# A change to a kernel

A Trainium2 kernel in raw Bass. Each change is traced through the code before it is run; then its result is given, and at the end why.

## The inputs

From the reference program:

~~~python
kernel_name = 'mk_gnn_ffn_d1_gnn_r8_d37eb0'
~~~

The reference program's inputs, by name, type and shape:

~~~text
x: float32 [6250, 256]
src: int32 [100000]
dst: int32 [100000]
L0_gnn_W1: float32 [512, 256]
L0_gnn_g1: float32 [512]
L0_gnn_b1: float32 [512]
L0_gnn_W2: float32 [256, 512]
L0_gnn_g2: float32 [256]
L0_gnn_b2: float32 [256]
L0_ffn_W1: float32 [256, 1024]
L0_ffn_b1: float32 [1024]
L0_ffn_Wg: float32 [1024, 8]
L0_ffn_bg: float32 [8]
L0_ffn_Wd: float32 [8, 1024, 256]
L0_ffn_bd: float32 [8, 256]
~~~

## The kernel

This version passes the check below. Parts that the changes do not touch are left out, as marked.

~~~python
from contextlib import ExitStack
import concourse.bass as bass
from concourse import mybir
F32, F16, I32, F32R = mybir.dt.float32, mybir.dt.float16, mybir.dt.int32, mybir.dt.float32r
I16, U8 = mybir.dt.int16, mybir.dt.uint8
ACT = mybir.ActivationFunctionType
ALU = mybir.AluOpType
AX = mybir.AxisListType
P = 128
N, C, IC, HID, NEXP, NE = 6250, 256, 512, 1024, 8, 100000
EPS = 1e-5
NT = -(-N // P)
NP_ = NT * P
LAST = N - (NT - 1) * P
KC, KI, KH = C // P, IC // P, HID // P
WIN = 5
# ... lines 17 to 22 left out
NADJ = max(DENSE)
NG = NT - DENSE[0]
NBUILT = NT - NADJ
HALF = 64
WJ = -(-HALF // WIN)
WP = NADJ * P // HALF
# ... lines 29 to 56 left out
NABS = KH * NEXP // 2
NITEM = NABS + XITEMS + W1ITEMS + WDITEMS
RAWR, PARTR = 4, 3
def gnn_ffn_kernel(nc, x, src, dst, w1t, g1, b1, w2t, g2, b2, fw1, fb1, fwg, fbg, fwd, fbd, out, upto=99):
    with ExitStack() as ctx:
        m = Names()
        m.sem = lambda name: ctx.enter_context(nc.semaphore(name))
# ... lines 64 to 80 left out
        m.at = at
        m.r1, m.r2, m.r3, m.r4, m.r5 = R1, R2, R3, R4, R5
# ... lines 83 to 94 left out
        m.ring_at = m.ff_at + 36864
        assert m.ring_at + 24576 <= R5 + 2 * WJ * WP * 4
        m.rows = at("rows", m.rows_at, [P, NT, RW], F32)
        m.w1 = at("fw1_parts", m.ff_at, [P, W1ITEMS, 2, 512], F16)
        m.end = END
        take = Place(m, R5)
# ... lines 101 to 105 left out
        m.id32 = small("id32", [P], F32)
# ... lines 107 to 143 left out
        m.ps = ctx.enter_context(nc.psum_tensor("ps", [P, 8, 512], F32))
        m.src_pad = nc.dram_tensor("src_pad", [EPAD], I32, kind="Internal").ap()
        m.dst_pad = nc.dram_tensor("dst_pad", [EPAD], I32, kind="Internal").ap()
        m.packed = nc.dram_tensor("packed", [EPAD], I32, kind="Internal").ap()
        m.edge_rows = nc.dram_tensor("edge_rows", [NROWS, P], I32, kind="Internal").ap()
        m.xn_dram = nc.dram_tensor("xn_dram", [NP_, 2 * C], F16, kind="Internal").ap()
        m.w1_dram = nc.dram_tensor("w1_dram", [W1ITEMS, P, 2 * 512], F16, kind="Internal").ap()
        m.wd_dram = nc.dram_tensor("wd_dram", [WDITEMS, P, 2 * 512], F16, kind="Internal").ap()
# ... lines 152 to 162 left out
        lead = prepare(nc, m, args)
# ... lines 164 to 179 left out
        self.m, self.next = m, start
# ... lines 181 to 196 left out
        last = dve.scalar_tensor_tensor(y, t, 1.5, y, ALU.add, ALU.mult)
# ... lines 198 to 202 left out
def prepare(nc, m, a):
    HP = EROWS
    NH = EW // P
# ... lines 206 to 212 left out
    at = lambda name, off, shape, dt: m.at(name, off, shape, dt)
# ... lines 214 to 218 left out
    take = Place(m, m.r3 + 37632)
# ... lines 220 to 224 left out
    take = Place(m, m.work)
    nodes, nodes16 = take("nodes", [P, NT], F32), take("nodes16", [P, NT], F32)
    rowf, rowi = take("nrowf", [P, NT], F32), take("nrowi", [P, NT], I32)
    cnt, first = take("cnt", [P, NT], F32), take("first", [P, NT + 1], F32)
    tri, ones16, hist = take("tri", [P, P], F16), take("ones16", [P, P], F16), take("hist", [P, NT], F16)
    step, lastrow = take("step", [P, P], F32), take("lastrow", [1, P], F32)
# ... lines 231 to 243 left out
    S = m.short_sem
    s_pad, s_dst, s_src, s_low, s_words, s_packed, s_rows, s_kept = (S("a_" + n) for n in ("pad", "dst", "src", "low", "words", "packed", "rows", "kept"))
# ... lines 246 to 260 left out
    def sync(sp):
        for pad, src, sem in ((dst_i, a.dst, s_dst), (src_i, a.src, s_src)):
            sp.dma_start(pad[0:FULL, :], src[0:FULL * EW].rearrange("(p n) -> p n", n=EW)).then_inc(sem, 16)
        sp.wait_ge(s_pad, 2)
        for pad, src, sem in ((dst_i, a.dst, s_dst), (src_i, a.src, s_src)):
            sp.dma_start(pad[FULL:FULL + 1, :], src[FULL * EW:(FULL + 1) * EW].rearrange("(p n) -> p n", n=EW)).then_inc(sem, 16)
            sp.dma_start(pad[FULL + 1:FULL + 2, 0:NE - (FULL + 1) * EW],
                         src[(FULL + 1) * EW:NE].rearrange("(p n) -> p n", p=1)).then_inc(sem, 16)
        sp.wait_ge(s_words, 2)
        sp.dma_start(m.packed.rearrange("(p n) -> p n", n=EW), words[:, :]).then_inc(s_packed, 16)
        sp.wait_ge(s_packed, 16)
        sp.wait_ge(s_xa, 16 * 3)
        sp.wait_ge(s_xb, 16 * 4)
        sp.dma_start(m.edge_rows, bass.AP(m.packed.tensor, 0, [[ROW, NROWS], [1, P]])).then_inc(s_rows, 16)
        sp.dma_start(m.dst_pad.rearrange("(p n) -> p n", n=EW), dst_i[:, :]).then_inc(s_kept, 16)
        sp.dma_start(m.src_pad.rearrange("(p n) -> p n", n=EW), src_i[:, :]).then_inc(s_kept, 16)
        scales[0](nc, sp)
        with nc.allow_non_contiguous_dma("batch norm's parameters to partitions"):
            for to, par in ((m.bn_g1, a.g1), (m.bn_b1, a.b1), (m.bn_g2, a.g2), (m.bn_b2, a.b2)):
                sp.dma_start(to[:, :], par.rearrange("(f p) -> p f", p=P)).then_inc(s_par, 16)
        for t0, t1 in STORES:
            sp.wait_ge(s_lo, t1)
            store_table(sp, m, m.table1, t0, t1, s_out)
        sp.wait_ge(s_par, 64)
        sp.wait_ge(s_kept, 32)
    def scalar(act):
        act.wait_ge(s_dst, 48)
        act.wait_ge(s_src, 48)
        for i in range(6):
            if i == 2:
                act.wait_ge(s_packed, 16)
            act.dma_start(m.x[:, 8 * i:8 * i + 8, :], a.x[1024 * i:1024 * (i + 1), :].rearrange("(t p) c -> p t c", p=P)
                          ).then_inc(s_xa if i < 3 else s_xb, 16)
        act.wait_ge(s_xtail, 1)
        act.dma_start(m.x[:LAST, NT - 1, :], a.x[(NT - 1) * P:N, :]).then_inc(s_xb, 16)
        act.wait_ge(s_shift, 1)
        for i in range(NT):
            act.activation(m.x[:, i, :], m.x[:, i, :], ACT.Identity, bias=shift[:, i:i + 1], scale=m.rstd[:, i:i + 1]).then_inc(s_xn, 1)
        act.wait_ge(s_edges, 16 * WJ)
        act.activation(lowf[:, :, :], bytes_of(edges[:, :, :])[:, :, :, 0], ACT.Copy).then_inc(s_lowf, 1)
        for b in range(NB):
            n = min(8, 2 * WJ - 8 * b)
            act.wait_ge(s_keyt, b + 1)
            act.activation(flat[:, 8 * b:8 * b + n, :], m.ps[:, KBANK[b], 0:n * WP].rearrange("e (k p) -> e k p", p=WP), ACT.Copy).then_inc(s_keys, 1)
        for n in range(BEFORE):
            keep_built(act, m, n)
        act.wait_ge(s_bs, 1)
        act.activation(m.bstart[:, :], m.ps[:, 6, 0:NT + 1], ACT.Copy).then_inc(s_bs, 1)
        act.wait_ge(s_xn, NT)
        act.wait_ge(s_kept, 32)
        act.wait_ge(scales[4], 1)
        act.wait_ge(s_scale, 1)
        for i in range(NT):
            act.activation(m.table1[:, i, :C], m.x[:, i, :], ACT.Copy, scale=scale[:, i:i + 1]).then_inc(s_hi, 1)
        act.wait_ge(s_lT, 1)
        act.activation(m.gloc[:, :, :].rearrange("p g j -> p (g j)"), m.ps[:, 5, 0:NL], ACT.Copy).then_inc(s_gl, 1)
        for n in range(BEFORE, GPB):
            keep_built(act, m, n)
# ... lines 319 to 427 left out
    def vector(dve):
# ... lines 429 to 444 left out
        wide = lambda k, n: head_f[:, k, :].unsqueeze(2).to_broadcast([HP, NH, n])
# ... lines 446 to 481 left out
        for s in range(2):
            half = slice(HALF * s, HALF * (s + 1))
# ... lines 484 to 543 left out
    lead = Names()
    lead.sync, lead.scalar, lead.gpsimd, lead.tensor, lead.vector = sync, scalar, gpsimd, tensor, vector
    lead.s_lo = s_lo
# ... lines 547 to 564 left out
    order, at, extra = [], [], list(range(NBUILT, NG))
# ... lines 566 to 580 left out
def window(w):
    half, j = divmod(w, WJ)
    return half, j, min(WIN, HALF - WIN * j)
def aggregate_tensors(m):
    a = Names()
    take = Place(m, m.work)
# ... lines 587 to 589 left out
    take = Place(m, x_at)
# ... lines 591 to 595 left out
    a.at, a.at_i, a.blk_i = take("x_at", [P, 1], F32), take("x_at_i", [1, 1], I32), take("x_blk_i", [1, 1], I32)
    a.cnt, a.cnt_i, a.end = take("x_cnt", [P, NT], F32), take("x_cnt_i", [P, NT], I32), take("x_end", [P, 2, NT], F32)
    a.first, a.sel, a.pick = take("x_first", [P, NT], F32), take("x_sel", [P, NT], F32), take("x_pick", [P, NT], F32)
    a.tmp = m.tmp_d
    a.raw, a.parts, a.xshift = take("cv_raw", [P, RAWR, 512], F32), m.at("cv_parts", m.r5, [P, PARTR, 1024], F16), a.pick
# ... lines 601 to 605 left out
    S = m.sem
# ... lines 607 to 617 left out
def convert(m, a, args):
    parts = lambda n: a.parts[:, (n - NABS) % PARTR, :]
# ... lines 620 to 629 left out
    def load(sp, n):
# ... lines 631 to 636 left out
        if what == "abs":
            k, q = divmod(i, NEXP // 2)
            from_, to = args.fwd[2 * q:2 * q + 2, k * P:(k + 1) * P, :].rearrange("e p c -> p e c"), raw(n).rearrange("p (e c) -> p e c", c=C)
        elif what == "x":
            if i < XITEMS - 1:
                from_, to = args.x[2 * i * P:2 * (i + 1) * P, :].rearrange("(t p) c -> p t c", p=P), raw(n).rearrange("p (t c) -> p t c", c=C)
            else:
                sp.wait_ge(a.s_zero, 2)
                from_, to = args.x[(NT - 1) * P:N, :], raw(n)[:LAST, 0:C]
        elif what == "w1":
            k, half = divmod(i, 2)
            from_, to = args.fw1[k * P:(k + 1) * P, half * 512:(half + 1) * 512], raw(n)
        else:
            e, k = divmod(i, KH // 2)
            from_, to = args.fwd[e, 2 * k * P:2 * (k + 1) * P, :].rearrange("(t p) c -> p t c", p=P), raw(n).rearrange("p (t c) -> p t c", c=C)
        sp.dma_start(to, from_).then_inc(a.s_raw[n % RAWR], 16)
    def store(sp, n):
# ... lines 654 to 657 left out
        if what == "x":
            k = min(2, NT - 2 * i)
            to = m.xn_dram[2 * i * P:(2 * i + k) * P, :].rearrange("(t p) c -> p t c", p=P)
            from_ = parts(n)[:, 0:512 * k].rearrange("p (t c) -> p t c", c=512)
        else:
            to, from_ = (m.w1_dram if what == "w1" else m.wd_dram)[i, :, :], parts(n)
# ... lines 664 to 718 left out
    def first(dve):
        dve.scalar_tensor_tensor(a.xshift[:, :], m.mean[:, :], -1.0, m.rstd[:, :], ALU.mult, ALU.mult).then_inc(a.s_zero, 1)
    return load, store, high, low, first
def one_hots(dve, m, n):
# ... lines 723 to 726 left out
    for i in range(2):
        half, j, _ = window(2 * g + i)
        w = 2 * (k - NBUILT) + half
        dve.tensor_scalar(a.oh_r[:, n % OHR, i, :], m.iota_r[:, :], m.keyrem[:, 1, j, w:w + 1], None, ALU.is_equal)
        last = dve.tensor_scalar(a.oh_k[:, n % OHR, i, :], m.iota_k[:, :], m.keyrem[:, 0, j, w:w + 1], None, ALU.is_equal)
# ... lines 732 to 737 left out
    at = 0
    for i in range(2):
        keys = window(2 * g + i)[2] * NT
        last = pe.matmul(m.ps[:, n % 3, at:at + keys], a.oh_r[:, n % OHR, i, :], a.oh_k[:, n % OHR, i, 0:keys],
                         start=True, stop=True)
        at += keys
    last.then_inc(a.s_build, 1)
def keep_built(act, m, n):
# ... lines 746 to 750 left out
    half, j, first = window(2 * g)
    d0, wide = half * HALF + WIN * j, first + window(2 * g + 1)[2]
# ... lines 753 to 759 left out
def aggregate(nc, m, args, second, table, agg, dis, lead=None):
# ... lines 761 to 779 left out
    def again(eng, before, each, after=None):
# ... lines 781 to 847 left out
    def v_again(dve):
        def before():
# ... lines 850 to 867 left out
            for k in range(6):
                of, to, by = a.end[:, k % 2, :], a.end[:, 1 - k % 2, :], 1 << k
# ... lines 870 to 875 left out
        def each(it):
# ... lines 877 to 975 left out
    def t_again(pe):
        def each(it):
# ... lines 978 to 1034 left out
    def p_again(pool):
        def each(it):
# ... lines 1037 to 1067 left out
    def s_again(sp):
        def each(it):
            sp.wait_ge(a.x_at, it + 1)
            sp.sem_inc(a.x_seen, 1)
            at = sp.value_load(a.at_i[0:1, 0:1], min_val=0, max_val=NE)
            for to, pad in ((a.src, m.src_pad), (a.dst, m.dst_pad)):
                sp.dma_start(to[:, :], pad[bass.ds(at, XT * P)].rearrange("(p j) -> p j", j=XT)).then_inc(a.x_idx, 16)
# ... lines 1075 to 1111 left out
def linear(nc, m, a):
    take = Place(m, m.work)
# ... lines 1114 to 1120 left out
    take = Place(m, m.r4)
# ... lines 1122 to 1125 left out
    S = m.middle_sem
# ... lines 1127 to 1155 left out
    with nc.Block() as block:
# ... lines 1157 to 1167 left out
        def _(pool):
# ... lines 1169 to 1172 left out
            pool.tensor_tensor(w2_lo[:, :, :], raw2[:, :, :], w2_hi[:, :, :].bitcast(F32), ALU.subtract).then_inc(s_w2lo, 1)
            for sem in m.early:
                pool.sem_clear(sem)
# ... lines 1176 to 1178 left out
            def step(i, q, k, n):
                if n is None or n >= HR:
                    pool.wait_ge(s_r, k + 2)
                    pool.wait_ge(s_mm2, i + (1 + 2 - HR))
                else:
                    pool.wait_ge(s_r, n // 2 + 1)
                pool.tensor_copy(four(h_hi, q), h_all[:, :, :, bass.ds(i * P, P)]).then_inc(s_hhi, 1)
            walk2(pool, step)
        @block.vector
        def _(dve):
# ... lines 1189 to 1191 left out
            def w_low(q):
                f0, f1 = HALVES[q]
                dve.wait_ge(s_whi, q + 1)
                dve.tensor_tensor(w_lo[:, :, f0:f1], raw[:, :, f0:f1], w_hi[:, :, f0:f1].bitcast(F32), ALU.subtract).then_inc(s_wlo, 1)
            def low(s, par):
                dve.wait_ge(s_uhi, s + 1)
                dve.tensor_tensor(u_lo[:, par, :, :], m.agg1[:, :, cols1(s)], u_hi[:, par, :, :].bitcast(F32),
                                  ALU.subtract).then_inc(s_ulo, 1)
# ... lines 1200 to 1226 left out
            dve.tensor_tensor(m.aff_b1[:, :], m.bn_b1[:, :], tmp[:, :], ALU.subtract).then_inc(s_aff, 1)
# ... lines 1228 to 1233 left out
            dve.sem_inc(s_tlo, 4)
            def split(i, q, n):
# ... lines 1236 to 1238 left out
                dve.tensor_tensor(four(h_lo, q), h_all[:, :, :, bass.ds(i * P, P)], four(h_hi, q).bitcast(F32), ALU.subtract).then_inc(s_split, 1)
            def table_low(i, bank):
                dve.wait_ge(s_thi, i + 1)
                dve.scalar_tensor_tensor(m.table2[:, bass.ds(i, 1), C:].rearrange("p a c -> p (a c)"), m.ps[:, bank, 0:C],
                                         m.dis2[:, bass.ds(i, 1)], m.table2[:, bass.ds(i, 1), :C].rearrange("p a c -> p (a c)"),
                                         ALU.mult, ALU.subtract).then_inc(s_tlo, 1)
# ... lines 1245 to 1253 left out
        def _(act):
            act.sem_inc(s_h, 4)
            act.wait_ge(s_raw, 16)
            def w_high(q):
                f0, f1 = HALVES[q]
                act.activation(w_hi[:, :, f0:f1], raw[:, :, f0:f1], ACT.Copy).then_inc(s_whi, 1)
            def high(s, par):
                act.wait_ge(s_mm, 2 * s + 2)
                act.activation(u_hi[:, par, :, :], m.agg1[:, :, cols1(s)], ACT.Copy).then_inc(s_uhi, 1)
            def evacuate(s, par):
                for q in range(2):
                    act.wait_ge(s_mm, 2 * s + (q + 1 + 4))
                    act.activation(h_of[q][:, :, cols1(s)], m.ps[:, 4 * par + 2 * q:4 * par + 2 * q + 2, 0:SB], ACT.Copy).then_inc(s_h, 1)
# ... lines 1267 to 1284 left out
            def table_high(i, bank):
                act.wait_ge(s_mm2, i + (1 + 2))
                act.activation(m.table2[:, bass.ds(i, 1), :C].rearrange("p a c -> p (a c)"), m.ps[:, bank, 0:C], ACT.Copy,
                               scale=m.dis2[:, bass.ds(i, 1)]).then_inc(s_thi, 1)
# ... lines 1289 to 1301 left out
        def _(pe):
            pe.sem_inc(s_mm, 4)
# ... lines 1304 to 1325 left out
            pe.sem_inc(s_mm2, 2)
# ... lines 1327 to 1336 left out
def finish_gnn(nc, m, a):
# ... lines 1338 to 1340 left out
    xnr = m.at("xn_ring", m.ring_at + RT * C * 4, [P, RT, 2 * C], F16)
    take = Place(m, m.work)
# ... lines 1343 to 1347 left out
    S = m.sem
    s_ve, s_mh, s_rs, s_aff, s_v, s_sum = (S("g_" + n) for n in ("ve", "mh", "rs", "aff", "v", "sum"))
    s_h, s_x1, s_ve3, s_rs3, s_shift3, s_wg = (S("g_" + n) for n in ("h", "x1", "ve3", "rs3", "shift3", "wg"))
    s_in = [S(f"g_in{q}") for q in range(RG)]
    pairs = [(2 * g, min(2, NT - 2 * g)) for g in range(-(-NT // 2))]
    groups = [(GT * q, min(GT, NT - GT * q)) for q in range(-(-NT // GT))]
    done = [-(-(t0 + k) // 2) for t0, k in groups]
# ... lines 1355 to 1361 stand in the diff
            if t0 + k < NT:
                sp.dma_start(xr[:, at:at + k, :], a.x[t0 * P:(t0 + k) * P, :].rearrange("(t p) c -> p t c", p=P)).then_inc(s_in[q % RG], 16)
            else:
                sp.dma_start(xr[:LAST, at, :], a.x[t0 * P:N, :]).then_inc(s_in[q % RG], 16)
            sp.dma_start(xnr[:, at:at + k, :], m.xn_dram[t0 * P:(t0 + k) * P, :].rearrange("(t p) c -> p t c", p=P)).then_inc(s_in[q % RG], 16)
        for q in range(RG):
            load(q)
# ... lines 1369 to 1374 stand in the diff
        sp.dma_start(m.w1[:, :, :, :].rearrange("p n h c -> p n (h c)"), m.w1_dram.rearrange("n p f -> p n f")).then_inc(gw.s_w1, 16)
        sp.wait_ge(s_h, len(pairs))
    def gpsimd(pool, beside):
        pool.memset(mh[:, :], -0.5).then_inc(s_mh, 1)
        pool.wait_ge(s_mh, 1)
        pool.wait_ge(s_ve, 1)
        pool.tensor_tensor(rs2[:, :], ve2[:, :], mh[:, :KC], ALU.pow).then_inc(s_rs, 1)
        for q, (t0, k) in enumerate(groups):
            t = slice(t0, t0 + k)
            pool.wait_ge(s_ve3, q + 1)
            pool.tensor_tensor(rs3[:, t], ve3[:, t], mh[:, t], ALU.pow).then_inc(s_rs3, 1)
            if q in beside:
                beside[q]()
    def vector(dve, beside):
# ... lines 1389 to 1397 left out
        dve.tensor_tensor(b2[:, :], m.bn_b2[:, :], tmp[:, :], ALU.subtract).then_inc(s_aff, 1)
# ... lines 1399 to 1406 left out
        def stats(g):
# ... lines 1408 to 1410 left out
            for i in range(t0, t0 + k):
                dve.bn_stats(st3[:, i, :], m.rows[:, i, 0:C]).then_inc(s_sum, 1)
            if t0 + k == sum(groups[q]):
                first, n = groups[q]
                t = slice(first, first + n)
                dve.wait_ge(s_sum, first + n)
# ... lines 1417 to 1420 left out
        def logit_weights():
# ... lines 1422 to 1424 left out
            dve.tensor_tensor(gw.wg[:, :, NEXP:], gw.wg_raw[:, :, :], gw.wg[:, :, 0:NEXP], ALU.subtract).then_inc(s_wg, 1)
        def shifts(q):
            first, n = groups[q]
# ... lines 1428 to 1445 left out
    def scalar(act, beside):
        def affine(q):
            t0, k = groups[q]
            for h in range(KC):
                v = m.agg2[:, h, t0 * P:(t0 + k) * P]
                last = act.activation(v, v, ACT.Identity, bias=b2[:, h:h + 1], scale=a2[:, h:h + 1])
            last.then_inc(s_v, 1)
        def normalise(q):
            t0, k = groups[q]
            act.wait_ge(s_shift3, q + 1)
            for i in range(t0, t0 + k):
                act.activation(m.rows[:, i, 0:C], m.rows[:, i, 0:C], ACT.Identity, bias=shift3[:, i:i + 1], scale=rs3[:, i:i + 1]).then_inc(m.s_normed, 1)
        act.wait_ge(s_aff, 1)
        AHEAD = 4
        for q in range(AHEAD):
            affine(q)
        for q in range(len(groups)):
            normalise(q)
            if q in beside:
                beside[q]()
            if q + AHEAD < len(groups):
                affine(q + AHEAD)
    def tensor(pe, beside):
        for g, (t0, k) in enumerate(pairs):
            q = t0 // GT
            if t0 % GT == 0:
                pe.wait_ge(s_in[q % RG], 32 * (q // RG + 1))
            if g >= 4:
                pe.wait_ge(s_x1, g - 3)
            pe.wait_ge(s_v, q + 1)
            for i in range(k):
                acc = m.ps[:, g % 4, i * C:(i + 1) * C]
                for n in range(2):
                    pe.matmul(acc, m.id16[:, :], xnr[:, (t0 + i) % RT, n * C:(n + 1) * C], start=n == 0, stop=False)
                for h in range(KC):
                    last = pe.matmul(acc[:, h * P:(h + 1) * P], m.agg2[:, h, (t0 + i) * P:(t0 + i + 1) * P], m.id32[:, :],
                                     start=False, stop=h == KC - 1)
            last.then_inc(s_h, 1)
            if g in beside:
                beside[g]()
        pe.wait_ge(s_wg, 1)
        pe.wait_ge(gw.s_w1, 16)
        pe.wait_ge(s_x1, len(pairs))
    lead = Names()
    lead.sync, lead.gpsimd, lead.vector, lead.scalar, lead.tensor = sync, gpsimd, vector, scalar, tensor
    return lead
def ffn_bounds(m, a):
    raw = m.at("w1f_abs", m.r1 + 20480, [P, KC, HID], F32)
    take = Place(m, m.r1 + 28672)
    wg_abs, babs = take("wg_abs", [P, KH, NEXP], F32), take("babs", [P, KH], F32)
    S = m.short_sem
# ... lines 1497 to 1521 left out
def ffn_powers(m):
    s_low, s_lowT, s_one, s_G = (m.sem("h_" + n) for n in ("low", "lowT", "one", "G"))
    m.s_powers = m.sem("h_powers")
    asum, rb, prod, low, one, inv = m.pw_asum, m.pw_rb, m.pw_prod, m.pw_low, m.pw_one, m.pw_inv
    def turn(pe):
        pe.wait_ge(s_low, 1)
        pe.transpose(m.ps[:1, 0, 0:P], low[:, :], m.id32[:, :])
        pe.transpose(m.ps[:1, 0, P:2 * P], m.hsum[:, :], m.id32[:, :]).then_inc(s_lowT, 1)
# ... lines 1530 to 1532 left out
    def on_vector(dve, stage):
# ... lines 1534 to 1540 left out
        if stage == 0:
# ... lines 1542 to 1547 left out
            dve.tensor_reduce(low[:, :], prod[:, :], AX.X, ALU.min).then_inc(s_low, 1)
# ... lines 1549 to 1552 left out
        else:
# ... lines 1554 to 1561 left out
            dve.sem_inc(m.s_powers, 1)
# ... lines 1563 to 1567 left out
UB = 4
QT, HFR = 4, 4
# ... lines 1570 to 1572 left out
def hidden_semaphores(m, tag):
    u = Names()
    u.first = 0
    u.tr = m.sem(f"{tag}_tr")
    u.xthi = m.sem(f"{tag}_xthi")
    u.xt = m.sem(f"{tag}_xt")
    u.up = m.sem(f"{tag}_up")
    u.gelu = m.sem(f"{tag}_gelu")
    u.hi = m.sem(f"{tag}_hi")
    u.own = m.sem(f"{tag}_own")
    u.split = m.sem(f"{tag}_split")
    u.done = m.sem(f"{tag}_done")
    return u
def pe_ahead(pe, u):
    pe.sem_inc(u.up, 2 * KH)
    pe.sem_inc(u.done, 2)
def dve_ahead(dve, u):
    dve.sem_inc(u.xt, 1)
    dve.sem_inc(u.split, KH)
def pe_transpose(pe, m, u, i, rows, ntile):
    pe.wait_ge(u.xt, i + (u.first + 1))
# ... lines 1594 to 1596 left out
    last.then_inc(u.tr, 1)
def pe_hidden(pe, m, u, i, par, ntile, between):
    n = ntile * P
    i = i + u.first
    pe.wait_ge(u.xt, i + 2)
    for h in range(KH):
        pe.wait_ge(u.gelu, i * KH + (h + 1))
        half, at = divmod(h * P, 512)
# ... lines 1605 to 1608 left out
        last.then_inc(u.up, 1)
        if h in between:
            between[h]()
def act_xt(act, m, u, i, par, ntile):
    i = i + u.first
    act.wait_ge(u.tr, i + 1)
    act.wait_ge(u.up, i * KH + KH)
    act.activation(m.xt_hi[:, par, :, 0:ntile * P],
                   m.ps[:, TBANK, :].rearrange("p (k n) -> p k n", k=KC)[:, :, 0:ntile * P], ACT.Copy).then_inc(u.xthi, 1)
def act_hidden(act, m, u, i, par, ntile, nxt):
    n = ntile * P
    i = i + u.first
    def high(h):
        if h in DVE_HIGH:
            return
        act.wait_ge(u.gelu, i * KH + (h + 1 + UB))
        act.activation(m.h_hi[:, par, h, 0:n], m.hf[:, h, 0:n], ACT.Copy, scale=m.beta[:, h:h + 1]).then_inc(u.hi, 1)
    for h in range(KH):
        act.wait_ge(u.up, i * KH + (h + 1 + 2 * KH))
# ... lines 1628 to 1637 left out
def dve_xt(dve, m, u, i, par, ntile):
    i = i + u.first
    dve.wait_ge(u.xthi, i + 1)
    dve.tensor_tensor(m.xt_lo[:, par, :, 0:ntile * P],
                      m.ps[:, TBANK, :].rearrange("p (k n) -> p k n", k=KC)[:, :, 0:ntile * P],
                      m.xt_hi[:, par, :, 0:ntile * P], ALU.subtract).then_inc(u.xt, 1)
def dve_hidden(dve, m, u, i, par, ntile, nxt, between={}):
# ... lines 1645 to 1647 left out
    for h in range(KH):
        if h in DVE_HIGH:
            dve.wait_ge(u.gelu, i * KH + (h + 1 + UB))
# ... lines 1651 to 1655 left out
        dve.scalar_tensor_tensor(m.h_lo[:, par, h, 0:n], m.hf[:, h, 0:n], m.beta[:, h:h + 1], m.h_hi[:, par, h, 0:n],
                                 ALU.mult, ALU.subtract).then_inc(u.split, 1)
# ... lines 1658 to 1662 left out
MAXT = 56
assert MAXT * P >= N + NEXP * (P - 1) - P + 1 and REG >= NP_ + P
RW = C + 3
def gate_weights(m):
    g = Names()
    take = Place(m, m.work + 6144)
    g.wg_raw, g.wg = take("wg_raw", [P, KH, NEXP], F32), take("wg", [P, KH, 2 * NEXP], F16)
    g.bg = take("bgB", [P, NEXP], F32)
    g.next = take.next
    g.s_w1, g.s_par = m.sem("i_w1"), m.sem("i_par")
    return g
def gate(nc, m, a, lead):
    rows = m.rows
    wg, bg = m.gw.wg, m.gw.bg
    take = Place(m, m.gw.next)
    tri, ones16 = take("tri", [P, P], F16), take("ones16", [P, P], F16)
    prio, run = take("prio", [P, NEXP], F32), take("run", [P, NEXP], F32)
    lg, mx = take("lg", [P, NT, NEXP], F32), take("mx", [P, QT], F32)
    now = take("now", [P, QT, NEXP], F32)
    sc, best = take("sc", [P, QT, NEXP], F32), take("best", [P, QT], F32)
    oh, ohf = take("oh", [P, 2, QT, NEXP], F16), take("ohf", [P, 2, QT, NEXP], F32)
    rk, slotf, slot = take("rk", [P, QT, NEXP], F32), take("slotf", [P, QT], F32), take("slot", [P, NT], I32)
# ... lines 1685 to 1700 stand in the diff
    (s_const, s_oh, s_rk, s_slot, s_scat,
     s_init, s_choose, s_place, s_lgfree, s_pads, s_stage, s_ex, s_prob, s_store) = (S("i_" + n) for n in (
         "const", "oh", "rk", "slot", "scat",
         "init", "choose", "place", "lgfree", "pads", "stage", "ex", "prob", "store"))
# ... lines 1705 to 1736 stand in the diff
            for e in range(NEXP):
                at = sp.value_load(padi[0:1, e:e + 1], min_val=e * REG, max_val=e * REG + NP_)
                sp.dma_start(m.sorted_rows[bass.ds(at, P), :], prow[:, :]).then_inc(s_padded, 16)
            sp.wait_ge(s_probS, 1)
# ... lines 1741 to 1743 left out
        def _(pool):
            pool.iota(rows[:, :, C].bitcast(I32), [[P, NT]], base=0, channel_multiplier=1).then_inc(s_const, 1)
# ... lines 1746 to 1752 left out
                               base=LAST - 1, pattern=[[0, 1]], channel_multiplier=-1).then_inc(s_const, 1)
            pool.iota(prow[:, C:C + 1].bitcast(I32), [[0, 1]], base=N, channel_multiplier=0).then_inc(s_const, 1)
            pool.iota(prio[:, :], [[-1, NEXP]], base=NEXP, channel_multiplier=0, allow_small_or_imprecise_dtypes=True).then_inc(s_const, 1)
            for t in (run, m.reg_base):
# ... lines 1757 to 1771 stand in the diff
                pool.wait_ge(u.done, i + 1)
                pool.tensor_scalar(h_hi[:, i % 2, h, 0:wide], hf[:, h % HFR, 0:wide], m.beta[:, h:h + 1], None, ALU.mult).then_inc(u.own, 1)
            def scatter(p):
                if not 0 <= p < NPAIR:
                    return
                pool.wait_ge(s_slot, p // 2 + 1)
                for t in range(2 * p, 2 * p + pair_tiles(p)):
# ... lines 1779 to 1793 stand in the diff
        @block.tensor
# ... lines 1795 to 1822 stand in the diff
                    pe.wait_ge(s_lgfree, i + 1)
                for j in range(ntile):
                    for n, h in enumerate((h_hi, h_lo)):
                        for k in range(KH):
# ... lines 1827 to 1829 left out
            def ranks(i, par, ntile, n):
                pe.wait_ge(s_oh, i + 1)
                if n is None or n > 2:
                    pe.wait_ge(s_slot, i)
                for j in range(ntile):
                    pe.matmul(m.ps[:, RB, j * NEXP:(j + 1) * NEXP], tri[:, :], oh[:, par, j, :], start=True, stop=j == 0)
                    for b in range(j):
                        pe.matmul(m.ps[:, RB, j * NEXP:(j + 1) * NEXP], ones16[:, :], oh[:, par, b, :], start=False, stop=b == j - 1)
# ... lines 1838 to 1854 stand in the diff
            for i in range(NQ - 2, NQ):
                ranks(i, i % 2, tiles(i), i)
            pe.wait_ge(s_prob, 1)
            pe.transpose(m.ps[:NT, 3, 0:P], m.probs[:, :], m.id32[:, :]).then_inc(s_probT, 1)
# ... lines 1859 to 1870 stand in the diff
                        return
                    act.wait_ge(u.gelu, i * KH + (h + 1 + UB))
                    act.activation(h_hi[:, par, h, 0:wide], hf[:, h % HFR, 0:wide], ACT.Copy, scale=m.beta[:, h:h + 1]).then_inc(u.hi, 1)
                for h in range(KH):
                    act.wait_ge(u.up, i * KH + (h + 1 + 2 * KH))
                    act.wait_ge(u.split, i * KH + (h + 1))
                    act.activation(hf[:, h % HFR, 0:wide], m.ps[:, h % UB, 0:wide], ACT.Gelu, bias=m.b1f[:, h:h + 1],
                                   scale=m.unscale[:, 0:1]).then_inc(u.gelu, 1)
                    if h == 0:
# ... lines 1880 to 1908 stand in the diff
                    ins.then_inc(s_choose, 1)
                    dve.wait_ge(s_choose, i * 7 + n)
                dve.wait_ge(u.done, i + 3)
                ps = m.ps[:, bank, 0:16 * ntile].rearrange("p (t e) -> p t e", e=16)
                l = now[:, t, :]
                lk(dve.scalar_tensor_tensor(l, ps[:, :, 0:NEXP], m.inv_g[:, 0:1], bg[:, :].unsqueeze(1).to_broadcast([P, ntile, NEXP]), ALU.mult, ALU.add), 1)
                lk(dve.scalar_tensor_tensor(l, ps[:, :, NEXP:], m.inv_g[:, 0:1], l, ALU.mult, ALU.add), 2)
                lk(dve.tensor_reduce(mx[:, t], l, AX.X, ALU.max), 3)
                lk(dve.tensor_tensor(l, l, mx[:, t].unsqueeze(2).to_broadcast([P, ntile, NEXP]), ALU.subtract), 4)
                dve.sem_inc(s_lgfree, 1)
                dve.tensor_copy(lg[:, bass.ds(QT * i, ntile), :], l)
                lk(dve.scalar_tensor_tensor(sc[:, t, :], l, 0.0, prio[:, :].unsqueeze(1).to_broadcast([P, ntile, NEXP]), ALU.is_equal, ALU.mult), 5)
                lk(dve.tensor_reduce(best[:, t], sc[:, t, :], AX.X, ALU.max), 6)
                lk(dve.tensor_tensor(ohf[:, par, t, :], sc[:, t, :], best[:, t].unsqueeze(2).to_broadcast([P, ntile, NEXP]), ALU.is_equal), 7)
# ... lines 1923 to 1925 left out
            def place(dve, i, par, ntile):
                t = slice(0, ntile)
# ... lines 1928 to 1931 left out
                lk(dve.tensor_tensor(rk[:, t, :], m.ps[:, RB, 0:NEXP * ntile].rearrange("p (t e) -> p t e", e=NEXP),
                                     run[:, :].unsqueeze(1).to_broadcast([P, ntile, NEXP]), ALU.add), 1)
                lk(dve.tensor_tensor(rk[:, t, :], rk[:, t, :], ohf[:, par, t, :], ALU.mult), 2)
# ... lines 1935 to 1941 stand in the diff
                    if h in POOL_HIGH:
                        dve.wait_ge(u.own, i * len(POOL_HIGH) + (POOL_HIGH.index(h) + 1))
                    else:
                        highs += 1
# ... lines 1946 to 1962 stand in the diff
                choose(dve, i, i % 2, tiles(i), LB if i < NQ - 1 else LASTB)
                place(dve, i - 1, (i - 1) % 2, tiles(i - 1))
            place(dve, NQ - 1, (NQ - 1) % 2, tiles(NQ - 1))
            dve.tensor_copy(padi[:, :], run[0:1, :]).then_inc(s_pads, 1)
            link(dve.tensor_tensor(nt[:, :], run[0:1, :], m.reg_base[0:1, :], ALU.subtract))
# ... lines 1968 to 1972 left out
            for to, by in ((tb, 1), (tb2, 2), (tb, 4)):
                link(dve.tensor_copy(to[:, 0:by], of[:, 0:by]))
                link(dve.tensor_tensor(to[:, by:NEXP], of[:, by:NEXP], of[:, 0:NEXP - by], ALU.add))
# ... lines 1976 to 1993 left out
def experts(nc, m, a):
    RB4 = 4
    take = Place(m, m.rows_at)
# ... lines 1997 to 2001 left out
    take = Place(m, m.ff_at + 8192)
    m.xt_hi, m.xt_lo = take("xt_hi", [P, 2, KC, 2 * P], F16), take("xt_lo", [P, 2, KC, 2 * P], F16)
# ... lines 2004 to 2008 left out
    S = m.sem
# ... lines 2010 to 2014 left out
    NPAIR = MAXT // 2
    DB = 5
    with nc.Block() as block:
        @block.sync
        def _(sp):
            def load(i, q):
                for j in range(2):
                    at = sp.value_load(m.tile_row[0:1, bass.ds(2 * i + j, 1)], min_val=0, max_val=NEXP * REG)
                    sp.dma_start(r[:, q, j, :], m.sorted_rows[bass.ds(at, P), :]).then_inc(s_row[q], 16)
            for i in range(RB4):
                load(i, i)
                if i == 0:
                    sp.dma_start(bd[:, :, :].rearrange("p e c -> p (e c)"), bass.AP(a.fbd.tensor, 0, [[0, P], [1, NEXP * C]])).then_inc(s_bd, 16)
# ... lines 2028 to 2032 left out
        def _(pool):
            pool.wait_ge(m.s_prob, 16)
            for i in range(NPAIR + 1):
                par, q = i % 2, i % RB4
                if i >= 2:
                    pool.wait_ge(s_st[par], 32 * (i // 2))
                    pool.sem_inc(s_used, 1)
# ... lines 2040 to 2049 left out
            for par in range(2):
                pool.wait_ge(s_st[par], 32 * (NPAIR // 2))
        @block.tensor
        def _(pe):
            pe_ahead(pe, u)
            def transpose(i, par, q, uses):
                pe.wait_ge(s_row[q], uses)
                pe_transpose(pe, m, u, i, lambda j, k: r[:, q, j, k * P:(k + 1) * P], 2)
            def down(pe, i, par):
                for j in range(2):
                    e = pe.value_load(m.tile_exp[0:1, bass.ds(2 * i + j, 1)], min_val=0, max_val=NEXP - 1)
                    if j == 0:
                        pe.wait_ge(u.split, KH * i + KH * (u.first + 2))
# ... lines 2063 to 2070 left out
            def step(i, q, k):
                par = q % 2
                pe_hidden(pe, m, u, i, par, 2, {1: lambda: transpose(i + 1, 1 - par, (q + 1) % RB4, k * 32 + 32 * (1 + (q + 1) // RB4))})
                down(pe, i - 1, 1 - par)
# ... lines 2075 to 2087 left out
        def _(act):
# ... lines 2089 to 2095 left out
            act.sem_inc(u.gelu, UB)
# ... lines 2097 to 2107 left out
        def _(dve):
            dve_ahead(dve, u)
            dve.sem_inc(s_y, 2)
            dve.sem_inc(s_out, 2)
            def results(i, par, k):
                e = [dve.value_load(m.tile_exp[0:1, bass.ds(2 * i + j, 1)], min_val=0, max_val=NEXP - 1) for j in range(2)]
                dve.wait_ge(u.done, i + (u.first + 3))
                dve.wait_ge(s_gx[par], k * 32 + 32)
                dve.wait_ge(s_xt1, i + 1)
                for j in range(2):
                    dve.scalar_tensor_tensor(y[:, par, j, :], m.ps[:, DB + j, 0:C], m.inv_g[:, 0:1],
                                             bd[:, bass.ds(e[j], 1), :].rearrange("p a c -> p (a c)"), ALU.mult, ALU.add).then_inc(s_y, 1)
# ... lines 2120 to 2155 left out
~~~

## The check

Each version is built for the chip and then run in the instruction-level simulator with its race detector on. The run must end, and the outputs must be finite and agree with the reference within bounds. A version can fail by a data race, a semaphore race, a deadlock, NaN or inf, wrong values, a read of memory that it has not written, or a refusal by the build. The simulator fills memory that was never written with NaN and refuses most reads of bytes that still belong to an earlier tile. The race detector takes semaphore waits and drains, with what follows from them, as order. Queue order serves between TensorE's matmuls and transposes, except in the row-tile case below; on another engine it does not order a compute instruction's write after an earlier compute instruction's read, whatever the distance. It also counts as data races, when nothing orders them, two engines on one PSUM bank and 32-partition quadrant, reads included; two matmuls from different row tiles of one tiling mode into one bank and quadrant; and two Pool instructions in which different Q7 cores both read or both write the same 16 partitions, the cores being counted from each operand's start partition. A wait on an engine's compute instruction covers its earlier compute instructions. Most reads of SBUF or PSUM bytes last written under another tensor's name are refused, padding included.

## Change 1, to the kernel above

~~~diff
--- before.py
+++ after.py
@@ -1355,7 +1355,7 @@
     gw = m.gw
     m.s_normed = S("g_normed")
     assert take.next <= m.work + 6144
-    def sync(sp):
+    def sync(sp, beside):
         def load(q):
             t0, k = groups[q]
             at = t0 % RT
@@ -1369,6 +1369,8 @@
         for q in range(len(groups) - RG):
             sp.wait_ge(s_x1, done[q])
             load(q + RG)
+            if q in beside:
+                beside[q]()
             if q == 3:
                 sp.dma_start(gw.wg_raw[:, :, :], a.fwg.rearrange("(k p) e -> p k e", p=P)).then_inc(gw.s_par, 16)
                 sp.dma_start(gw.bg[:, :], bass.AP(a.fbg.tensor, 0, [[0, P], [1, NEXP]])).then_inc(gw.s_par, 16)
@@ -1685,16 +1687,17 @@
     valid = take("valid", [P, 1], F32)
     padi, prow = take("padi", [1, NEXP], I32), take("prow", [P, RW], F32)
     probT = take("probT", [NT, P], F32)
-    stage = take("stage", [P, 2, 2, C], F32)
     tv, tb, nt, nti = take("tv", [1, 64], F32), take("tb", [1, NEXP], F32), take("nt", [1, NEXP], F32), take("nti", [1, NEXP], I32)
     te, tr_, tf = take("te", [1, 64], F32), take("tr_", [1, 64], F32), take("tf", [1, 64], F32)
     tb2 = take("tb2", [1, NEXP], F32)
     m.probs = take("probs", [P, NT], F32)
     take = Place(m, m.ff_at + 8192)
-    xt_hi, xt_lo = take("q_xt_hi", [P, 2, KC, QT * P], F16), take("q_xt_lo", [P, 2, KC, QT * P], F16)
+    xt = take("q_xt", [P, 2, 2, 2, KC, 2 * P], F16)
+    parts = take("q_parts", [P, QT, 2, KC, 2, P], F16)
     hf = take("q_hf", [P, HFR, QT * P], F32)
     h_hi, h_lo = take("q_h16_hi", [P, 2, KH, QT * P], F16), take("q_h16_lo", [P, 2, KH, QT * P], F16)
-    assert take.next <= m.ring_at + 24576
+    assert take.next <= m.r5 + 2 * WJ * WP * 4
+    s_cast, s_low, s_xt = m.sem("i_cast"), m.sem("i_low"), [m.sem("i_xt0"), m.sem("i_xt1")]
     tq, tw = (hf[0:1, q, :].rearrange("a (e t) -> a e t", t=64) for q in range(2))
     u = hidden_semaphores(m, "quad")
     S = m.sem
@@ -1705,32 +1708,48 @@
     s_probT, s_probS, s_padded = S("i_probT"), S("i_probS"), S("i_padded")
     m.s_prob, m.s_wd = s_store, S("i_wd")
     NPAIR, NQ = -(-NT // 2), -(-NT // QT)
-    TB, LB, LASTB, RB = (4, 7), 5, 4, 6
+    LB, LASTB, RB = 5, 4, 6
     tiles = lambda i: min(QT, NT - QT * i)
     pair_tiles = lambda p: min(2, NT - 2 * p)
     assert NT % QT == 1 and NQ % 2 == 1
     def steps(eng, step):
         for i in range(4):
-            step(eng, i, i % 2, i)
+            step(eng, i, i % 2, i, None)
         with eng.Fori(2, NQ // 2 - 1) as k:
-            step(eng, 2 * k, 0, None)
-            step(eng, 2 * k + 1, 1, None)
+            step(eng, 2 * k, 0, None, k)
+            step(eng, 2 * k + 1, 1, None, k)
         for i in range(NQ - 3, NQ):
-            step(eng, i, i % 2, i)
+            step(eng, i, i % 2, i, None)
     def to_come(n):
         if n is None:
             return 2
         return -(-tiles(n + 1) // 2) if n + 1 < NQ else 0
-    def transposed(par, half, ntile):
-        return (slice(None), par, slice(None), slice(half * 2 * P, half * 2 * P + ntile * P))
+    def rows_by(t, n):
+        return rows[:, t:t + n, 0:C].rearrange("p t (k c) -> p k t c", c=P)
     with nc.Block() as block:
         @block.sync
         def _(sp):
-            lead.sync(sp)
-            for e in range(0, NEXP, 2):
+            def turn(p):
+                n, par = pair_tiles(p), p // 2 % 2
+                sp.wait_ge(s_low, p + 1)
+                if p >= 4:
+                    sp.wait_ge(u.up, (p // 2 + 1) * KH)
+                if n == 2:
+                    to, from_ = xt[:, par, p % 2, :, :, :].rearrange("c h k n -> c (h k n)"), parts[:, p % 4, :, :, :, :]
+                    sp.dma_start_transpose(to.rearrange("c (b n) -> c b n", n=P), from_.rearrange("p h k j c -> p (h k j c)")).then_inc(s_xt[par], 16)
+                else:
+                    for h in range(2):
+                        for k in range(KC):
+                            sp.dma_start_transpose(xt[:, par, p % 2, h, k, 0:P].unsqueeze(1), parts[:, p % 4, h, k, 0, :]).then_inc(s_xt[par], 16)
+            def load_wd(e):
                 n = KH // 2
                 sp.dma_start(m.wd[:, e:e + 2, :, :, :, :].rearrange("p e k h t c -> p (e k) (h t c)"),
                              m.wd_dram[e * n:(e + 2) * n, :, :].rearrange("n p f -> p n f")).then_inc(m.s_wd, 16)
+            lead.sync(sp, {8: lambda: (turn(0), turn(1))})
+            for p in range(2, NPAIR):
+                turn(p)
+                if 4 <= p < 8:
+                    load_wd(2 * (p - 4))
             sp.wait_ge(s_const, 8)
             sp.dma_start(m.sorted_rows[NEXP * REG:NEXP * REG + P, :], prow[:, :]).then_inc(s_padded, 16)
             sp.wait_ge(s_pads, 1)
@@ -1757,15 +1776,15 @@
                 pool.iota(t[:, :], [[REG, NEXP]], base=0, channel_multiplier=0, allow_small_or_imprecise_dtypes=True).then_inc(s_const, 1)
             pool.iota(tv[:, :], [[1, 64]], base=0, channel_multiplier=0, allow_small_or_imprecise_dtypes=True).then_inc(s_const, 1)
             pool.wait_ge(s_const, 8)
-            def copy(p):
+            def cast(p):
                 if p >= NPAIR:
                     return
                 n = pair_tiles(p)
-                if p >= 2:
-                    pool.wait_ge(u.tr, p - 1)
+                if p >= 4:
+                    pool.wait_ge(s_xt[p // 2 % 2], 32 * (p // 4))
                 else:
-                    pool.wait_ge(m.s_normed, 2 * p + 2)
-                pool.tensor_copy(stage[:, p % 2, 0:n, :], rows[:, 2 * p:2 * p + n, 0:C]).then_inc(s_stage, 1)
+                    pool.wait_ge(m.s_normed, 2 * p + n)
+                pool.tensor_copy(parts[:, p % 4, 0, :, 0:n, :], rows_by(2 * p, n)).then_inc(s_cast, 1)
             def high(i, h):
                 wide = tiles(i) * P
                 pool.wait_ge(u.gelu, i * KH + (h + 1 + UB))
@@ -1779,15 +1798,15 @@
                     n = P if t < NT - 1 else LAST
                     pool.indirect_dma_start(m.sorted_rows, bass.IndirectOffsetOnAxis(ap=slot[:n, t:t + 1], axis=0),
                                             rows[:n, t, :], None).then_inc(s_scat, 16)
-            lead.gpsimd(pool, {4: lambda: copy(0), 5: lambda: copy(1)})
+            lead.gpsimd(pool, {4: lambda: cast(0), 5: lambda: cast(1)})
             pool.wait_ge(m.s_normed, NT)
             for p in (2, 3):
-                copy(p)
+                cast(p)
             for i in range(NQ):
                 for half in range(2):
                     high(i, POOL_HIGH[half])
                     scatter(2 * (i - 3) + half)
-                    copy(2 * i + (4 + half))
+                    cast(2 * i + (4 + half))
             for p in range(2 * (NQ - 3), NPAIR):
                 scatter(p)
             pool.wait_ge(s_scat, 16 * NT)
@@ -1795,28 +1814,22 @@
         def _(pe):
             pe.sem_inc(u.up, 2 * KH)
             pe.sem_inc(u.done, 2)
-            def transpose(p, par, ntile):
-                pe.wait_ge(s_stage, p + 1)
-                pe.wait_ge(u.xt, p + 1)
-                for j in range(ntile):
-                    for k in range(KC):
-                        last = pe.transpose(m.ps[:, TB[par], k * 2 * P + j * P:k * 2 * P + (j + 1) * P],
-                                            stage[:, par, j, k * P:(k + 1) * P], m.id32[:, :])
-                last.then_inc(u.tr, 1)
-            def hidden(i, par, n, between):
-                wide = (QT if n is None else tiles(n)) * P
+            def hidden(i, par, n, k):
+                halves, each = (2, 2 * P) if n is None or tiles(n) == QT else (1, P)
+                wide = halves * each
                 for h in range(KH):
                     if h == 0:
-                        pe.wait_ge(u.xt, i * 2 + (4 if n is None else 2 + -(-tiles(n) // 2)))
+                        if n is None:
+                            pe.wait_ge(s_xt[par], k * 32 + 32)
+                        else:
+                            pe.wait_ge(s_xt[par], 32 * (n // 2) + (32 if tiles(n) == QT else 16 * 2 * KC))
                     pe.wait_ge(u.gelu, i * KH + (h + 1))
                     half, at = divmod(h * P, 512)
-                    for q, (w, x) in enumerate(((0, xt_hi), (1, xt_hi), (0, xt_lo))):
-                        for k in range(KC):
-                            last = pe.matmul(m.ps[:, h % UB, 0:wide], m.w1[:, 2 * k + half, w, at:at + P], x[:, par, k, 0:wide],
-                                             start=q == 0 and k == 0, stop=q == 2 and k == KC - 1)
+                    for q, (w, x) in enumerate(((0, 0), (1, 0), (0, 1))):
+                        for c in range(KC):
+                            last = pe.matmul(m.ps[:, h % UB, 0:wide].rearrange("p (a n) -> p a n", a=halves), m.w1[:, 2 * c + half, w, at:at + P],
+                                             xt[:, par, 0:halves, x, c, 0:each], start=q == 0 and c == 0, stop=q == 2 and c == KC - 1)
                     last.then_inc(u.up, 1)
-                    if h in between:
-                        between[h]()
             def logits(i, par, ntile, bank=LB):
                 pe.wait_ge(u.split, i * KH + (KH + HFR))
                 if bank == LB:
@@ -1838,17 +1851,13 @@
                 for j in range(ntile):
                     last = pe.matmul(m.ps[:, RB, QT * NEXP:(QT + 1) * NEXP], ones16[:, :], oh[:, par, j, :], start=j == 0, stop=j == ntile - 1)
                 last.then_inc(s_rk, 1)
-            def step(pe, i, par, n):
-                between = {}
-                for half in range(to_come(n)):
-                    ntile = 2 if n is None else min(2, tiles(n + 1) - 2 * half)
-                    between[1 + 3 * half] = lambda half=half, ntile=ntile: transpose(2 * i + (2 + half), half, ntile)
-                hidden(i, par, n, between)
+            def step(pe, i, par, n, k):
+                hidden(i, par, n, k)
                 if n is None or n >= 2:
                     ranks(i - 2, par, QT, n)
                 if n is None or n >= 1:
                     logits(i - 1, 1 - par, QT)
-            lead.tensor(pe, {16: lambda: transpose(0, 0, 2), 18: lambda: transpose(1, 1, 2)})
+            lead.tensor(pe, {})
             pe.wait_ge(s_const, 8)
             steps(pe, step)
             logits(NQ - 1, (NQ - 1) % 2, tiles(NQ - 1), LASTB)
@@ -1859,12 +1868,7 @@
         @block.scalar
         def _(act):
             act.sem_inc(u.gelu, UB)
-            def xt_high(p, i, par, half, ntile):
-                act.wait_ge(u.tr, p + 1)
-                act.wait_ge(u.up, i * KH + KH)
-                act.activation(xt_hi[transposed(par, half, ntile)],
-                               m.ps[:, TB[half], :].rearrange("p (k n) -> p k n", k=KC)[:, :, 0:ntile * P], ACT.Copy).then_inc(u.xthi, 1)
-            def step(act, i, par, n):
+            def step(act, i, par, n, k):
                 wide = (QT if n is None else tiles(n)) * P
                 def high(h):
                     if h in POOL_HIGH:
@@ -1880,29 +1884,21 @@
                         act.wait_ge(u.done, i + 1)
                     else:
                         high(h - 1)
-                    if h in (2, 5) and (h - 2) // 3 < to_come(n):
-                        half = (h - 2) // 3
-                        xt_high(2 * i + (2 + half), i + 1, 1 - par, half, 2 if n is None else min(2, tiles(n + 1) - 2 * half))
                 high(KH - 1)
-            def first():
-                for half in range(2):
-                    xt_high(half, 0, 0, half, 2)
-            lead.scalar(act, {6: first})
+            lead.scalar(act, {})
             steps(act, step)
             act.wait_ge(s_oh, NQ)
             act.activation(lg[:, :, :], lg[:, :, :], ACT.Exp).then_inc(s_ex, 1)
         @block.vector
         def _(dve):
             link = chain_on(m, dve)
-            dve.sem_inc(u.xt, 2)
             dve.sem_inc(u.split, HFR)
             dve.sem_inc(s_lgfree, 1)
             link(dve.memset(ones16[:, :], 1.0))
-            def xt_low(p, par, half, ntile):
-                dve.wait_ge(u.xthi, p + 1)
-                dve.tensor_tensor(xt_lo[transposed(par, half, ntile)],
-                                  m.ps[:, TB[half], :].rearrange("p (k n) -> p k n", k=KC)[:, :, 0:ntile * P],
-                                  xt_hi[transposed(par, half, ntile)], ALU.subtract).then_inc(u.xt, 1)
+            def x_low(p, q, t, ntile):
+                dve.wait_ge(s_cast, p + 1)
+                dve.tensor_tensor(parts[:, q, 1, :, 0:ntile, :], rows[:, bass.ds(t, ntile), 0:C].rearrange("p t (k c) -> p k t c", c=P),
+                                  parts[:, q, 0, :, 0:ntile, :], ALU.subtract).then_inc(s_low, 1)
             def choose(dve, i, par, ntile, bank=LB):
                 t = slice(0, ntile)
                 def lk(ins, n):
@@ -1935,7 +1931,7 @@
                 lk(dve.tensor_tensor(run[:, :], run[:, :], m.ps[:, RB, QT * NEXP:(QT + 1) * NEXP], ALU.add), 3)
                 lk(dve.tensor_reduce(slotf[:, t], rk[:, t, :], AX.X, ALU.add), 4)
                 dve.tensor_copy(slot[:, bass.ds(QT * i, ntile)], slotf[:, t]).then_inc(s_slot, 1)
-            def step(dve, i, par, n):
+            def step(dve, i, par, n, k):
                 wide = (QT if n is None else tiles(n)) * P
                 highs = 0
                 for h in range(KH):
@@ -1946,17 +1942,16 @@
                         dve.wait_ge(u.hi, i * (KH - len(POOL_HIGH)) + highs)
                     dve.scalar_tensor_tensor(h_lo[:, par, h, 0:wide], hf[:, h % HFR, 0:wide], m.beta[:, h:h + 1], h_hi[:, par, h, 0:wide],
                                              ALU.mult, ALU.subtract).then_inc(u.split, 1)
-                    if h in (2, 5) and (h - 2) // 3 < to_come(n):
-                        half = (h - 2) // 3
-                        xt_low(2 * i + (2 + half), 1 - par, half, 2 if n is None else min(2, tiles(n + 1) - 2 * half))
-                    if h == 0 and (n is None or n >= 3):
+                    if h < to_come(n):
+                        x_low(2 * i + (2 + h), 2 * (1 - par) + h, QT * i + (QT + 2 * h), 2 if n is None else min(2, tiles(n + 1) - 2 * h))
+                    if h == 2 and (n is None or n >= 3):
                         place(dve, i - 3, 1 - par, QT)
-                    if h == 1 and (n is None or n >= 2):
+                    if h == 3 and (n is None or n >= 2):
                         choose(dve, i - 2, par, QT)
             def first():
                 for half in range(2):
-                    xt_low(half, 0, half, 2)
-            lead.vector(dve, {22: first})
+                    x_low(half, half, 2 * half, 2)
+            lead.vector(dve, {16: first})
             dve.wait_ge(s_const, 8)
             steps(dve, step)
             for i in range(NQ - 2, NQ):
~~~

### Trace

1. Hunks in order.
- `lead.sync` gains `beside`, called after `load(q + RG)`.
- `stage` is dropped. `xt` and `parts` replace `q_xt_hi`/`q_xt_lo` at `ff_at + 8192`, the space assert gets another bound, and semaphores `i_cast`, `i_low`, `i_xt0`, `i_xt1` appear.
- `TB` (banks 4 and 7) goes and `steps` passes `k`.
- SP gets `turn` (DMA transposes), and `load_wd` moves later.
- Pool: `copy` becomes `cast` into `parts[.., 0]`.
- PE: transposes go, and `hidden` reads `xt` after `s_xt[par]`.
- ACT: `xt_high` goes.
- DVE: `x_low` writes `parts[.., 1]`; `place` moves to h=2, `choose` to h=3; the first call moves to pair 16.

2. Constants. NT = 49, NPAIR = 25, NQ = 13, `tiles(12)` = 1, KC = 2, KH = 8. `steps` emits quads 0..3, then k = 2, 3, 4 (quads 4..9), then 10, 11, 12.

3. Space in bytes per partition, relative to `ff_at`. `w1` takes 0..8192, `xt` (2·2·2·2·256·2) to 16384, `parts` (4·2·2·2·128·2) to 24576, `hf` to 32768, `h_hi` to 49152 and `h_lo` to 65536. The old end was 57344 and the old bound 36864 + 24576 = 61440. The new bound is `m.r5 + 2 * WJ * WP * 4`, which only has to exceed the ring end by 4096. R5, `ff_at` and DENSE are left out, so this total cannot be closed. WJ = 13, and `keyrem` is indexed with the same extents; the printed lines do not settle its liveness or placement.

4. Does the ring of the lead (36864..61440) collide with the moved buffers? `xt` and `parts` end at 24576, below it. `h_hi` and `h_lo` overlap it. Their first write follows `u.gelu`, which follows `u.up` from `hidden(0)`, which follows `pe.wait_ge(s_x1, len(pairs))` and all PE reads of `xnr`. PE also waited on every `s_in` load. The chain orders all ring uses. `parts` is written in the lead, where `hf` used to lie untouched until later; whether `agg2` or another live tensor is there is in lines left out.

5. `s_xt` counts. A full pair adds 16, so a quad adds 32 to `s_xt[i % 2]`. PE waits `k * 32 + 32`: quad 4 has k = 2, target 96, and quads 0, 2, 4 give 96. Quad 9 has k = 4, target 160, and quads 1, 3, 5, 7, 9 give 160. Quad 12 waits 32·6 + 16·4 = 256; six even quads give 192 and pair 24 issues four transposes, 64. Exact.

6. Can a later transfer fill a wait early? The Trainium skill's DMA page warns that two DMAs on one semaphore make partial counts meaningless. Every wait here is for the whole amount issued. The next transfers of the same parity, from `turn(p)`, need `u.up >= (p // 2 + 1) * KH`. For p = 4 that is 24, and 16 are given ahead, so `hidden(0)` is complete and has passed its wait. For p = 24 it is 104, real 88, quads 0..10. This also protects `xt[par]` from being overwritten while read. Closed.

7. `parts` reuse. `cast(4)` waits `s_xt[0] >= 32`, both pairs of quad 0. `cast(6)` waits `s_xt[1] >= 32`, quad 1. `cast(24)` waits 192, quads 0..10 even. Slot p % 4 was read by pair p - 4, in exactly those quads. `cast(5)` waits 32 again, already met by the order of `cast(4)`. DVE's write of the low half waits `s_cast >= p + 1`, which carries the Pool wait with it. `turn` waits `s_low >= p + 1`, which carries both writes.

8. Indices of `x_low`. In step i, h = 0, 1: p = 2i + 2 + h, slot `2 * (1 - par) + h`. For i = 4: p = 10, slot 2 = 10 % 4. For i = 5: p = 12, slot 0. The row tile is 4i + 4 + 2h = 2p. At i = 11 `to_come` is 1 and ntile = 1; at i = 12 it is 0. So `s_low` reaches 2 + 22 + 1 = 25, which is what `turn(24)` waits for. `rows` is normalised: `cast` waits `2 * p + n` or NT, and DVE inherits that.

9. Layout of the transpose. Source columns are (h k j c) = 1024; the destination is [c, 8, 128] with block (h, k, j). In `xt` the last dimension 256 is (j, row), so block b lands at its (h, k, j). PE reads `xt[:, par, 0:halves, x, c, 0:each]`, two runs of 256, into 512 output columns in the order pair, tile, row; this matches the old order. The products (w0, x0), (w1, x0), (w0, x1) are unchanged. For pair 24 only j = 0 is written and only j = 0 is transposed, so no unwritten bytes are read.

10. Legality. The elements are F16, the partition count is 128, the destination is SBUF, and the issuer is SP, as the Trainium skill's DMA transpose constraints ask. All transposes come from SP, so there is one stream; Pool's scatters are plain and need nothing. The Pool and DVE operands have three free dimensions and sit in SBUF from partition 0. The matmul moving count is 512 in one bank.

11. Start-up. RT·2048 = 24576 gives RT = 12; GT and RG are not printed, but with RT = GT·RG and GT = QT, there are 13 groups and q = 8 is inside `range(10)`. There `done[8]` = 18. DVE runs `first` at pair 16, waiting for casts 0 and 1 issued by Pool at groups 4 and 5; `cast(1)` needs `s_normed` 4. Those depend on statistics of groups up to 5, before pair 16. No cycle is visible. The lead's remaining loads now also wait behind `turn(1)`.

12. Does moving `place` to h=2 block Pool? Pool in iteration i does `high(i, POOL_HIGH[0])`, then `scatter(2(i-3))` waiting for `place(i - 3)`, then `high(i, POOL_HIGH[1])`. DVE reaches h=2 without `POOL_HIGH[1]` only if that is above 2. Its value is left out, so this stays open. `x_low` at step i needs casts 2i + 2 and 2i + 3, done in Pool iteration i - 1. Steady state moves.

13. Moved `choose` and the PE waits. `ranks(i - 2)` and `logits(i - 1)` come after all of `hidden(i)`, while `choose(i - 2)` at h=3 needs `u.done` i + 1, that is `logits(i - 2)` of the previous PE step. `place(i - 3)` needs ranks from step i - 1. No cycle. Bank 6 is rewritten after `s_slot`, bank 5 after `s_lgfree`. Banks 4 and 7 lose their users, so `LASTB` gains no partner.

14. Removed waits. `u.tr`, `u.xthi` and `u.xt` lose both increments and waits in the quad block, including `dve.sem_inc(u.xt, 2)`. `load_wd(2 * (p - 4))` for p = 4..7 covers e = 0, 2, 4, 6, so `m.s_wd` still totals 64.

15. Weighing. Counts, slots and layouts agree from first to last trip. What stays open is the placement of `parts` and the longer end of `h_lo`, and `POOL_HIGH[1]`. The riskiest new access is the transpose write to `xt` over a quad still being multiplied, closed by `sp.wait_ge(u.up, (p // 2 + 1) * KH)`. The forecast is a pass.

Verdict before the run: it passes the check (chance of passing: 70 in 100).

### Result

The version passed the check. It also gave the right result on a Trainium2 chip.

## Why change 1 passed

A near version failed with a data race:

~~~text
RaceCondition: Single-core race (core 0)
WRITE(xn_ring_16803) without proper synchronization with prior op WRITE(q_parts_16849) which is Pool instruction #848, but this WRITE is only synchronized with Pool instructions through #846. The current op is SDMA packets on HWDGE queue of SP (qSPDynamicHW) engines 0,1,2,3,4,5,6,7,8,9,10,11,12,13,14,15 (#267 on engine 0).
Prior Instruction I-17119 :  PL TensorCopy wait:S[g_normed]>=2 out=[dt.float16@q_parts_16849_set:[[4096, 128], [1, 512]]] in=[dt.float32@rows_59_set:[[12691, 128], [128, 2], [259, 2], [1, 128]]]  update:S[i_cast]++1
[cut]
~~~

From that version to this one:

~~~diff
--- before.py
+++ after.py
@@ -1694,7 +1694,7 @@
     take = Place(m, m.ff_at + 8192)
     xt = take("q_xt", [P, 2, 2, 2, KC, 2 * P], F16)
+    parts = take("q_parts", [P, QT, 2, KC, 2, P], F16)
     hf = take("q_hf", [P, HFR, QT * P], F32)
     h_hi, h_lo = take("q_h16_hi", [P, 2, KH, QT * P], F16), take("q_h16_lo", [P, 2, KH, QT * P], F16)
-    parts = take("q_parts", [P, QT, 2, KC, 2, P], F16)
     assert take.next <= m.r5 + 2 * WJ * WP * 4
     s_cast, s_low, s_xt = m.sem("i_cast"), m.sem("i_low"), [m.sem("i_xt0"), m.sem("i_xt1")]
~~~

The easiest place to break was the position of `parts`. Pool writes it during the lead, through `lead.gpsimd(pool, {4: lambda: cast(0), 5: lambda: cast(1)})`, while SP still refills `xn_ring`.

From `m.ff_at`, the printed bound gives RT = 12 if the ring fills its 24576 bytes. `xn_ring` is then at 49152..61440. In the near version `take("q_parts", ...)` came after `h_lo`, so `parts` lay at 57344..65536 and its slot 0 at 57344..59392, inside the ring. The message names this pair: the Pool TensorCopy with `wait:S[g_normed]>=2`, which is `cast(0)`, and SP's DMA write of `xn_ring`. SP's ring reload waits for `s_x1`, which does not cover that cast.

Here `parts` is taken straight after `xt`, at 16384..24576, and the ring starts at 36864. What overlaps the ring now is `h_hi` and `h_lo`. They are written only after the first matmul group of `hidden(0)`, behind `pe.wait_ge(s_x1, len(pairs))`, when all ring loads have landed and been used.

The rule, from the message, is that one engine's compute write and another engine's DMA write to the same bytes need a wait between them. Here the bytes are disjoint. Reuse of `xt` and of the `parts` slots is held by `sp.wait_ge(u.up, (p // 2 + 1) * KH)` and `pool.wait_ge(s_xt[p // 2 % 2], 32 * (p // 4))`.

The trace in hindsight. The forecast was right. Step 4 decided it: it placed `parts` below the ring, which is what separates this version from the near one, and ordered `h_hi` and `h_lo` behind the ring's last use. It noted that `parts` is written in the lead, but not that a place after `h_lo` would have put it in the ring. Steps 5 to 8 recount correctly: targets 96, 160 and 256, real `u.up` 88, and `s_low` 25.



Step 3 (`keyrem`, the end of `h_lo`), step 4 (`agg2`), step 11 (GT, RG) and step 12 (`POOL_HIGH`) rested on left-out lines or a guess. The pass settles for the simulator that the space assert holds, that nothing live collides with `parts` or `h_lo`, and that the order of Pool and DVE does not deadlock. The correct run on the chip agrees.

To carry over. When work on a hand-placed buffer is moved into an earlier phase, compute its byte range against every buffer that phase still refills. An order of `take` calls that suits late buffers can put an early one inside a live DMA ring.
